# A change to a kernel

A Trainium2 kernel in raw Bass. Each change is traced through the code before it is run; then its result is given, and at the end why.

## The inputs

The reference program's inputs, by name, type and shape:

~~~text
L0_attn_x: float32 [8, 512, 128]
L0_attn_Wq: float32 [4, 128, 128]
L0_attn_bq: float32 [4, 128]
L0_attn_Wk: float32 [4, 128, 128]
L0_attn_bk: float32 [4, 128]
L0_attn_Wv: float32 [4, 128, 128]
L0_attn_bv: float32 [4, 128]
L0_attn_Wo: float32 [4, 128, 128]
L0_attn_bo: float32 [4, 128]
L0_attn_W1: float32 [4, 128, 512]
L0_attn_b1: float32 [4, 512]
L0_attn_W2: float32 [4, 512, 128]
L0_attn_b2: float32 [4, 128]
L0_attn_g1: float32 [4, 128]
L0_attn_be1: float32 [4, 128]
L0_attn_g2: float32 [4, 128]
L0_attn_be2: float32 [4, 128]
L0_attn_gf: float32 [128]
L0_attn_bef: float32 [128]
L0_ffn_router_w: float32 [128, 16]
L0_ffn_router_b: float32 [16]
L0_ffn_w_gate: float32 [16, 128, 176]
L0_ffn_w_up: float32 [16, 128, 176]
L0_ffn_w_down: float32 [16, 176, 128]
L0_ffn_sw_gate: float32 [128, 176]
L0_ffn_sw_up: float32 [128, 176]
L0_ffn_sw_down: float32 [176, 128]
L0_c: float32 [8, 128]
L0_wmod: float32 [128, 768]
~~~

## The kernel

This version passes the check below. Parts that the changes do not touch are left out, as marked.

~~~python
# ... lines 1 to 3 stand in the diff
F32 = mybir.dt.float32
BF16 = mybir.dt.bfloat16
U32 = mybir.dt.uint32
ALU = mybir.AluOpType
ACT = mybir.ActivationFunctionType
AXX = mybir.AxisListType.X
ds = bass.ds
P = 128
B, S, D = 8, 512, 128
L, H, HD, FF = 4, 16, 8, 512
NT = S // P
TILES = B * NT
EV = HD + 1
CW = EV * D
CB = CW // 3
SW = EV * H
FC = FF // P
STEPS = L * B
# ... lines 22 to 27 stand in the diff
    engine.wait_ge(sem, value)
def wait_apart(engine, sem, value, ready, *more):
    waits = ((sem, value),) + more
    for _, value in waits:
        if not isinstance(value, int):
            engine.compute_val(value)
    engine.wait_ge(ready, 1)
    for sem, value in waits:
        wait(engine, sem, value)
def adaln_block_kernel(nc, x, Wq, bq, Wk, bk, Wv, bv, Wo, bo, W1, b1, W2, b2, g1, be1, g2, be2, gf, bef,
                       router_w, router_b, w_gate, w_up, w_down, sw_gate, sw_up, sw_down, c, wmod, out):
    E = router_w.shape[1]
    F = w_gate.shape[2]
    FA, FB = P, F - P
    TOK = B * S
    CAP = -(-5 * 2 * TOK // (4 * E))
    CT = CAP // P
    HC = CAP // 2
    assert CAP % (2 * P) in (0, P) and HC <= 512 and CAP % P == 0
    ROWS = E * CAP
    MODS = 6 * D
    x_v = x.rearrange("b (n p) d -> b p n d", p=P)
    out_v = out.rearrange("b (n p) d -> b p n d", p=P)
    mod_dram = nc.dram_tensor("mod_scratch", [B, MODS], F32, kind="Internal").ap()
    xe_dram = nc.dram_tensor("expert_in_scratch", [ROWS + 2 * TOK, D], F32, kind="Internal").ap()
    ye_dram = nc.dram_tensor("expert_out_scratch", [ROWS, D], F32, kind="Internal").ap()
    xe_tiles = xe_dram[0:ROWS, :].rearrange("(e p j) d -> e p (j d)", e=E, p=P)
    ye_tiles = ye_dram.rearrange("(e p j) d -> e p (j d)", e=E, p=P)
    with ExitStack() as ctx:
        def sb(name, shape, dt=F32):
            return ctx.enter_context(nc.sbuf_tensor(name, shape, dt))
        def sem(name):
            return ctx.enter_context(nc.semaphore(name))
# ... lines 61 to 72 left out
        wo = sb("wo", [P, L, D])
        w1 = sb("w1", [P, L, FF])
        w2 = sb("w2", [P, L, FC, D])
        b1c = sb("b1c", [P, L, FC])
        gains = sb("gains", [P, 4, L, D])
        gfb = sb("gfb", [P, 2, D])
        BR = 1 + 5 * L * D // 32
        assert 2 * E == 32
        bias3 = sb("bias3", [3, BR * 32], BF16)
        bias3_l = bias3[:, 32:].rearrange("r (n l d) -> r n l d", n=5, l=L)
        rb3 = bias3[:, 0:E]
        eps3 = sb("eps3", [3, SW], BF16)
        bias_f = sb("bias_f", [BR, 32])
        bias_parts = sb("bias_parts", [BR, 3, 32], BF16)
        cT = sb("cT", [P, B])
        csT = sb("csT", [P, B])
# ... lines 89 to 91 left out
        mod = sb("mod", [P, B, 6, D])
# ... lines 93 to 107 left out
        room = sb("room", [P, 5 * TILES * E])
# ... lines 109 to 122 left out
        hT = sb("hT", [P, FC, S])
# ... lines 124 to 138 left out
        ps_y = ps[:, 7, :]
        x_loaded = sem("x_loaded")
        row0_loaded = sem("row0_loaded")
# ... lines 142 to 152 stand in the diff
        const_step = sem("const_step")
        setup_step = sem("setup_step")
        c_silu = sem("c_silu")
        mod_ps = sem("mod_ps")
        mod8_ready = sem("mod8_ready")
        bias_ready = sem("bias_ready")
        x_ready = sem("x_ready")
        names = """xs_load w1_load x1s_load
            xt_ps qkv_ps qt_ps cum_ps inter_ps att_t_ps wo_ps h_ps x1t_ps w2_ps
            xt_sb er_ready v_sb qt_sb att_t_sb gelu_done x1t_sb
            qk_ready p_done kvt_done kvm_ready red_done tot_done rden_done att_ready y1_done st1_done mv1_done
            var1_ready norm1_done y2_done st2_done mv2_done var2_ready norm2_done
            kv_ready rstd1_ready shift1_ready less_mean2_ready shift2_ready xg1_done x1_ready rstd2_ready xg2_done""".split()
        (xs_load, w1_load, x1s_load,
         xt_ps, qkv_ps, qt_ps, cum_ps, inter_ps, att_t_ps, wo_ps, h_ps, x1t_ps, w2_ps,
         xt_sb, er_ready, v_sb, qt_sb, att_t_sb, gelu_done, x1t_sb,
         qk_ready, p_done, kvt_done, kvm_ready, red_done, tot_done, rden_done, att_ready, y1_done, st1_done,
         mv1_done, var1_ready, norm1_done, y2_done, st2_done, mv2_done, var2_ready, norm2_done,
         kv_ready, rstd1_ready, shift1_ready, less_mean2_ready, shift2_ready, xg1_done, x1_ready, rstd2_ready, xg2_done) = [sem(n) for n in names]
        out_stored = sem("out_stored")
        def active(i, back):
            return not isinstance(i, int) or 0 <= i // NT - back < STEPS
# ... lines 175 to 184 left out
        def steps(engine, body, head_step, tail_step):
            for j in range(3):
                head_step(j)
            for k in range(-1, 4):
                body(k * NT)
                for j in HEAD[k + 1]:
                    head_step(j)
            with engine.Fori(4 * NT, (STEPS - 1) * NT, NT) as i:
                body(i)
            for k in range(STEPS - 1, STEPS + 3):
                body(k * NT)
                for j in DRAIN[k - STEPS + 1]:
                    tail_step(j)
            for j in range(DRAIN[-1][-1] + 1, B + 3):
                tail_step(j)
# ... lines 200 to 208 left out
        f_xn, g_xn = (room[:, n * S:(n + 1) * S].rearrange("p (n d) -> p n d", n=NT) for n in (1, 2))
        bef_ga = room[:, S:S + B * D].rearrange("p (b d) -> p b d", b=B)
        gh = xs
        rw = sb("rw", [P, E])
        swg = sb("swg", [P, 2, F])
        swd = sb("swd", [P, 2, D])
        sil_a, sil_b, hid_a, hid_b = (hT[:, j, :] for j in range(FC))
        ysh = sb("ysh", [P, NT, D])
        TE = TILES * E
        lg, pr, oh0, oh1, ra = (room[:, n * TE:(n + 1) * TE].rearrange("p (t e) -> p t e", e=E) for n in range(5))
        oh = (oh0, oh1)
        rb = prod[:, S:S + TE].rearrange("p (t e) -> p t e", e=E)
        selb = sb("selb", [P, TILES, E], BF16)
        rmax = sb("rmax", [P, TILES])
        rsum = sb("rsum", [P, TILES])
        vk = [sb(f"vk{k}", [P, TILES]) for k in range(2)]
        first_at = sb("first_at", [P, TILES])
        keep = [sb(f"keep{k}", [P, TILES]) for k in range(2)]
        slot = [sb(f"slot{k}", [P, TILES]) for k in range(2)]
        tmp32 = sb("tmp32", [P, TILES])
        wgt = sb("wgt", [P, 2, TILES])
        scat_u = sb("scat_u", [P, TILES, 2], U32)
# ... lines 231 to 237 stand in the diff
        xes = kv_room[:, 0:2 * CAP].rearrange("p (a c) -> p a c", a=2)
        w2_room = w2[:, :, :, :].rearrange("p l c d -> p (l c d)")
        gains_room = gains[:, :, :, :].rearrange("p g l d -> p (g l d)")
# ... lines 241 to 246 left out
        yg = w1[:, :, :].rearrange("p l f -> p (l f)").rearrange("p (a k d) -> p a k d", a=2, k=2 * NT)
        ymix = kv_room[:, 4 * CAP:4 * CAP + S].rearrange("p (n d) -> p n d", n=NT)
        yout = kv_room[:, 4 * CAP + S:4 * CAP + 3 * S].rearrange("p (a n d) -> p a n d", a=2, n=NT)
        tail_names = """z_stats z_mv z_var z_less_mean z_rstd z_shift z_norm z_scaled f_stats f_mv f_var f_less_mean f_rstd f_shift f_norm f_gain x2_ready gf_ga_ready bef_ga_ready
            x0_shifted g_stats g_mv g_var g_less_mean g_rstd g_shift g_norm g_scaled h_ready gh_done xh_ready
            sw_loaded ht_ps ht_sb lg_ps lg_sb shg_ps sil_done
            hid_done shd_ps ysh_done xsh_done lg_shift lg_exp route_step cnt_ready cnt_ps route_ready xe_zeroed zrow_ready
# ... lines 254 to 256 left out
        q = {n: sem(n) for n in tail_names}
# ... lines 258 to 271 left out
        def rows(engine, body, step=NT, end=TILES):
# ... lines 273 to 282 left out
        def sp_tail(sp):
# ... lines 284 to 286 left out
            with sp.Fori(2, B, 2) as r:
                b = even(r - 2) + 2
                for par in range(2):
                    sp.wait_ge(scat[par], b * 64)
                    sp.dma_start(hs2[:, par, :, :], Hr[:, ds((b + par) * NT, NT), :]).then_inc(hs2_load[par], 16)
            def expert_weights(e, par):
                wait(sp, q["ye_ps"], e - 1)
                for n, w in enumerate((w_gate, w_up)):
                    sp.dma_start(ewg[:, par, n, :], w[ds(e, 1)].rearrange("a k f -> (a k) f")).then_inc(ew_load[par], 16)
                sp.dma_start(ewd[:, par, 0, :], w_down[ds(e, 1), 0:FA, :].rearrange("a k f -> (a k) f")).then_inc(ew_load[par], 16)
                sp.dma_start(ewd[0:FB, par, 1, :], w_down[ds(e, 1), FA:F, :].rearrange("a k f -> (a k) f")).then_inc(ew_load[par], 16)
            def expert_rows(e, par):
                wait(sp, q["xet_ps"], e - 1)
                sp.dma_start(xes[:, par, :], xe_tiles[ds(e, 1)].rearrange("a p c -> (a p) c")).then_inc(xe_load[par], 16)
# ... lines 301 to 322 left out
            sp.wait_ge(q["xe_zeroed"], 16 * E)
# ... lines 324 to 354 left out
        def dve_head_step(dve, j):
            if j > 0:
                b = j - 1
                dve.wait_ge(q["z_norm"], b + 1)
                dve.wait_ge(mod_loaded if b else mod0_loaded, 16 * (B - 1) if b else 16)
                dve.tensor_tensor(X[:, tile_rows(b), :], z_xn[:, :, :], wide(mod[:, b:b + 1, 1, :]), ALU.mult).then_inc(q["z_scaled"], 1)
            if j < B:
                dve.wait_ge(x_loaded if j else row0_loaded, 16 * (B - 1) if j else 16)
                dve_statistics(dve, j, "z", x0, z_st)
            if j > 0:
                dve.wait_ge(q["z_scaled"], j)
                dve.tensor_tensor(X[:, tile_rows(j - 1), :], X[:, tile_rows(j - 1), :], wide(mod[:, j - 1:j, 0, :]), ALU.add
                                  ).then_inc(x_ready, NT)
            if j < B:
                dve_moments(dve, j, "z", z_st, z_mean_var)
# ... lines 370 to 375 left out
        def dve_tail_step(dve, j):
            if 0 <= j - 1 < B:
                b = j - 1
                dve.wait_ge(q["f_norm"], b + 1)
                dve.wait_ge(q["gf_ga_ready"], 1)
                dve.tensor_tensor(X[:, tile_rows(b), :], f_xn[:, :, :], wide(mod[:, b:b + 1, 2, :]), ALU.mult).then_inc(q["f_gain"], 1)
            if j < B:
                dve.wait_ge(x_ready, LAST - TILES + (j + 1) * NT)
                dve_statistics(dve, j, "f", X, f_st)
            if 0 <= j - 1 < B:
                b = j - 1
                dve.wait_ge(q["x0_shifted"], b + 1)
                dve.wait_ge(q["f_gain"], b + 1)
                dve.tensor_tensor(X[:, tile_rows(b), :], X[:, tile_rows(b), :], x0[:, tile_rows(b), :], ALU.add).then_inc(q["x2_ready"], 1)
            if j < B:
                dve_moments(dve, j, "f", f_st, f_mean_var)
            if 0 <= j - 2 < B:
                b = j - 2
                dve.wait_ge(q["g_norm"], b + 1)
                dve.tensor_tensor(Hr[:, tile_rows(b), :], g_xn[:, :, :], wide(mod[:, b:b + 1, 4, :]), ALU.mult).then_inc(q["g_scaled"], 1)
            if 0 <= j - 1 < B:
                b = j - 1
                dve.wait_ge(q["x2_ready"], b + 1)
                dve_statistics(dve, b, "g", X, g_st)
            if 0 <= j - 2 < B:
                b = j - 2
                dve.wait_ge(q["g_scaled"], b + 1)
                dve.tensor_tensor(Hr[:, tile_rows(b), :], Hr[:, tile_rows(b), :], wide(mod[:, b:b + 1, 3, :]), ALU.add).then_inc(q["h_ready"], 1)
            if 0 <= j - 1 < B:
                dve_moments(dve, j - 1, "g", g_st, g_mean_var)
# ... lines 406 to 410 left out
        def shift_input(pool, k):
            if k == 1:
                pool.wait_ge(mod0_loaded, 16)
                pool.wait_ge(mod_loaded, 16 * (B - 1))
# ... lines 415 to 417 left out
                pool.tensor_tensor(mod[:, :, 2, :], mod[:, :, 2, :], gfb[:, 0:1, :].to_broadcast([P, B, D]), ALU.mult
# ... lines 419 to 423 left out
        def act_tail_step(act, j):
# ... lines 425 to 429 left out
            if 0 <= b < B:
                act.wait_ge(q["ht_ps"], b + 1)
                act.activation(hT_all[:, b * S:(b + 1) * S], ps[:, 3, :], ACT.Copy).then_inc(q["ht_sb"], 1)
                act.wait_ge(q["lg_ps"], b + 1)
                act.activation(lg[:, tile_rows(b), :].rearrange("p t e -> p (t e)"), ps[:, 0, 0:NT * E], ACT.Copy).then_inc(q["lg_sb"], 1)
        def pe_tail_step(pe, j):
            b = j - 3
            if not 0 <= b < B:
                return
            if b == 0:
                pe.wait_ge(v_sb, TILES * L)
                pe.wait_ge(p_done, TILES * L)
            pe.wait_ge(q["h_ready"], b + 1)
            wait(pe, q["ht_sb"], b)
            for n in range(NT):
                mm = pe.transpose(ps[:, 3, n * P:(n + 1) * P], Hr[:, b * NT + n, :], ident[:, :])
# ... lines 446 to 448 left out
            for n in range(NT):
                o = ps[:, 0, n * E:(n + 1) * E]
                pe.matmul(o, ones3[:, :], rb3, start=True, stop=False)
                mm = pe.matmul(o, hT_all[:, (b * NT + n) * P:(b * NT + n + 1) * P], rw[:, :], start=False, stop=True)
            mm.then_inc(q["lg_ps"], 1)
        def pool_tail(pool):
            pool.wait_ge(xt_ps, TILES * L)
            pool.wait_ge(q["g_norm"], B)
            def add_h(i):
                wait_apart(pool, q["h_ready"], i // NT + 1, consts_ready, (q["xh_ready"], i // NT))
                pool.tensor_tensor(gh[:, :, :], rows_of(Hr, i), modulation(i, 5), ALU.mult).then_inc(q["gh_done"], 1)
                wait_apart(pool, q["gh_done"], i // NT + 1, consts_ready)
# ... lines 461 to 463 left out
            pool.wait_ge(q["xe_zeroed"], 16 * E)
            def indices(source, b, par, count):
                pool.tensor_copy(idx_s[:, par, :].rearrange("p (t k) -> p t k", k=2),
                                 source[:, ds(b * NT, NT), :]).then_inc(q["idx_ready"], 1)
                wait_apart(pool, q["idx_ready"], count, consts_ready)
# ... lines 469 to 496 left out
        def pe_tail(pe):
            pe.wait_ge(y1_done, TILES * L)
            pe.wait_ge(y2_done, TILES * L)
            pe.wait_ge(q["lg_sb"], B)
            pe.wait_ge(q["ht_sb"], B)
            def gate_up(rhs, weights, halfbank, before, after):
                for bank, (n, lo, rows) in enumerate(((0, 0, FA), (0, FA, FB), (1, 0, FA), (1, FA, FB))):
                    wait_apart(pe, *before[bank], bias_ready)
                    pe.matmul(ps[0:rows, bank, 0:halfbank], weights[:, n, lo:lo + rows], rhs, start=True, stop=True
                              ).then_inc(after[bank], 1)
            def shared(i):
                r = i // NT
                before = ((q["esa_done"], r), (q["esb_done"], r), (q["eha_done"], r), (q["ehb_done"], r))
                gate_up(hT_all[:, ds(first(i) * P, S)], swg, S, before, (q["ga_ps"], q["gb_ps"], q["ua_ps"], q["ub_ps"]))
            def shared_down(i):
# ... lines 512 to 514 left out
                for n in range(NT):
                    o = ps[:, 5, n * P:(n + 1) * P]
                    pe.matmul(o, hid_a[:, n * P:(n + 1) * P], swd[:, 0, :], start=True, stop=False)
                    mm = pe.matmul(o, hid_b[0:FB, n * P:(n + 1) * P], swd[0:FB, 1, :], start=False, stop=True)
# ... lines 519 to 533 left out
            def hidden(e, par, half):
# ... lines 535 to 538 left out
                before = ((q["esa_done"], use), (q["esb_done"], use), (q["eha_done"], use), (q["ehb_done"], use))
# ... lines 540 to 549 left out
            pe.wait_ge(q["ysh_done"], TILES)
# ... lines 551 to 560 left out
        def act_tail(act):
            act.wait_ge(q["lg_shift"], 1)
            act.activation(pr[:, :, :], ra[:, :, :], ACT.Exp).then_inc(q["lg_exp"], 1)
            def rows_9(r):
                act.wait_ge(q["ga_ps"], r + 1)
                wait(act, q["eha_done"], r)
                act.activation(sil_a[:, :], ps[:, 0, :], ACT.Silu).then_inc(q["esa_done"], 1)
                act.wait_ge(q["gb_ps"], r + 1)
                wait(act, q["ehb_done"], r)
                act.activation(sil_b[0:FB, :], ps[0:FB, 1, :], ACT.Silu).then_inc(q["esb_done"], 1)
# ... lines 571 to 576 left out
            def gates(e, half):
# ... lines 578 to 580 left out
                act.activation(esil_a[:, :], ps[:, 0, 0:HC], ACT.Silu).then_inc(q["esa_done"], 1)
                act.wait_ge(q["gb_ps"], use + 1)
                wait(act, q["ehb_done"], use)
                act.activation(esil_b[0:FB, :], ps[0:FB, 1, 0:HC], ACT.Silu).then_inc(q["esb_done"], 1)
            def finish(e, par):
# ... lines 586 to 590 left out
                act.dma_start(ye_tiles[ds(e, 1)].rearrange("a p c -> (a p) c"), yes[:, par, :]).then_inc(ye_store[par], 16)
# ... lines 592 to 601 left out
        def dve_tail(dve):
            done = [0]
            def then(ins):
                done[0] += 1
                ins.then_inc(q["route_step"], 1)
                dve.wait_ge(q["route_step"], done[0])
# ... lines 608 to 665 left out
            def rows_14(i):
# ... lines 667 to 673 left out
                dve.tensor_tensor(hid_b[0:FB, :], sil_b[0:FB, :], ps[0:FB, 3, :], ALU.mult).then_inc(q["ehb_done"], 1)
# ... lines 675 to 680 left out
            def expert(e, par):
                for half in range(2):
                    use = B + 2 * e + half
                    part = slice(half * HC, (half + 1) * HC)
# ... lines 685 to 687 left out
                    dve.tensor_tensor(ehid_a[:, par, part], esil_a[:, :], ps[:, 2, 0:HC], ALU.mult).then_inc(q["eha_done"], 1)
                    dve.wait_ge(q["esb_done"], use + 1)
                    dve.wait_ge(q["ub_ps"], use + 1)
                    dve.tensor_tensor(ehid_b[0:FB, par, part], esil_b[0:FB, :], ps[0:FB, 3, 0:HC], ALU.mult).then_inc(q["ehb_done"], 1)
            experts(dve, expert)
            dve.wait_ge(q["xsh_done"], TILES)
            def rows_15(r):
                b = even(r)
                for par in range(2):
                    base = (b + par) * NT
# ... lines 698 to 702 left out
                    for n in range(NT):
                        dve.wait_ge(q["mix1_done"], b * 4 + par * 4 + n + 1)
                        dve.scalar_tensor_tensor(out=ymix[:, n, :], in0=yg[:, par, 2 * n + 1, :], scalar=wgt[:, 1, ds(base + n, 1)],
# ... lines 706 to 708 left out
                    dve.tensor_tensor(yout[:, par, :, :], ymix[:, :, :], mod[:, ds(b + par, 1), 5, :].to_broadcast([P, NT, D]), ALU.mult
                                      ).then_inc(q["mixg_done"], 1)
                    dve.wait_ge(q["mixg_done"], b + par + 1)
                    dve.tensor_tensor(yout[:, par, :, :], yout[:, par, :, :], X[:, ds(base, NT), :], ALU.add).then_inc(out_ready[par], 1)
# ... lines 713 to 715 left out
        def _(sp):
            sp.dma_start(cT[:, :], c.rearrange("b d -> d b"), allow_slow_non_contiguous=True).then_inc(c_loaded, 16)
            sp.dma_start(wmod_s[:, :], wmod).then_inc(c_loaded, 16)
            sp.dma_start(x0[:, 0:NT, :], x_v[0]).then_inc(row0_loaded, 16)
            for n, w in enumerate((Wq, Wk, Wv)):
                sp.dma_start(wqkv[:, :, n * D:(n + 1) * D], w.rearrange("l k n -> k l n")).then_inc(qkv_loaded, 16)
            for b in range(1, B):
                sp.dma_start(x0[:, b * NT:(b + 1) * NT, :], x_v[b]).then_inc(x_loaded, 16)
# ... lines 724 to 755 stand in the diff
                    row = tile_of(i, 2, 0)
# ... lines 757 to 768 stand in the diff
        def _(pool):
            done = [0]
            def then(ins):
                done[0] += 1
                ins.then_inc(const_step, 1)
                pool.wait_ge(const_step, done[0])
            then(pool.memset(ident[:, :], 0.0))
            pool.affine_select(out=ident[:, :], in_=ident[:, :], compare_op=ALU.not_equal, fill=1.0, base=0,
                               pattern=[[-1, P]], channel_multiplier=1).then_inc(consts_ready, 1)
            then(pool.memset(tri[:, :], 1.0))
            pool.affine_select(out=tri[:, :], in_=tri[:, :], compare_op=ALU.is_ge, fill=0.0, base=0,
                               pattern=[[1, P]], channel_multiplier=-1).then_inc(consts_ready, 1)
            then(pool.memset(tri_before[:, :], 1.0))
            pool.affine_select(out=tri_before[:, :], in_=tri_before[:, :], compare_op=ALU.is_gt, fill=0.0, base=0,
                               pattern=[[1, P]], channel_multiplier=-1).then_inc(consts_ready, 1)
            then(pool.memset(headmask[:, :, :], 1.0))
            then(pool.affine_select(out=headmask[:, :, :], in_=headmask[:, :, :], compare_op=ALU.is_ge, fill=0.0,
# ... lines 786 to 791 stand in the diff
            pool.memset(v1[:, :, HD, :], 1.0).then_inc(consts_ready, 1)
            then(pool.iota(iota_i[:, 0:E], pattern=[[-1, E]], base=E, channel_multiplier=0))
            pool.tensor_copy(rank16[:, :], iota_i[:, 0:E]).then_inc(consts_ready, 1)
            then(pool.iota(iota_i[:, E:2 * E], pattern=[[CAP, E]], base=0, channel_multiplier=0))
# ... lines 796 to 802 stand in the diff
                wait(pool, cum_ps, i + n - 3)
                pool.tensor_tensor(
                    kv[:, n, :].rearrange("p (e h d) -> p e h d", e=EV, h=H),
                    qk[:, n, 1, :].rearrange("p (h d) -> p h d", h=H).unsqueeze(1).to_broadcast([P, EV, H, HD]),
                    v1[:, n, :, :].unsqueeze(3).to_broadcast([P, EV, H, HD]),
# ... lines 808 to 814 stand in the diff
                    if active(i, 1):
                        w, par = i + s - 4, s % 2
                        wait_apart(pool, mv1_done, w + 1, consts_ready)
# ... lines 818 to 822 left out
                        wait_apart(pool, rstd1_ready, w + 1, consts_ready)
# ... lines 824 to 827 left out
                    if s == 2 and active(i, 3):
                        wait_apart(pool, mv2_done, i - 8, consts_ready, (norm2_done, i - 12))
# ... lines 830 to 836 left out
                    if active(i, 1):
                        layer = layer_of(i, 1)
                        wait_apart(pool, norm1_done, w + 1, consts_ready)
                        pool.tensor_tensor(xg1[:, :], xn1[:, par, :], gains[:, 0, ds(layer, 1), :].rearrange("p a d -> p (a d)"), ALU.mult
                                           ).then_inc(xg1_done, 1)
                        wait_apart(pool, xg1_done, w + 1, consts_ready)
                        pool.tensor_tensor(X[:, ds(tile_of(i, 1, s), 1), :].rearrange("p a d -> p (a d)"), xg1[:, :],
                                           gains[:, 1, ds(layer, 1), :].rearrange("p a d -> p (a d)"), ALU.add).then_inc(x1_ready, 1)
                    if s == 3 and active(i, 3):
                        layer = layer_of(i, 3)
                        wait_apart(pool, norm2_done, i - 8, consts_ready)
                        pool.tensor_tensor(xg2[:, :, :], xn2[:, :, :],
                                           gains[:, 2, ds(layer, 1), :].to_broadcast([P, NT, D]), ALU.mult
                                           ).then_inc(xg2_done, 4)
                        wait_apart(pool, xg2_done, i - 8, consts_ready)
                        pool.tensor_tensor(X[:, ds(tile_of(i, 3, 0), NT), :], xg2[:, :, :],
                                           gains[:, 3, ds(layer, 1), :].to_broadcast([P, NT, D]), ALU.add
                                           ).then_inc(x_ready, 4)
            steps(pool, step, lambda j: pool_head_step(pool, j), lambda j: pool_tail_step(pool, j))
            pool_tail(pool)
        @block.tensor
        def _(pe):
            pe.wait_ge(c_silu, 1)
            pe.wait_ge(c_loaded, 32)
# ... lines 861 to 868 stand in the diff
                    pe.wait_ge(bias_ready, 16 * 3)
                wait_apart(pe, v_sb, i + n, bias_ready)
                if n == 0:
                    wait(pe, xt_sb, i + 4)
                layer = layer_of(i, 0)
                pe.matmul(ps_qkv.rearrange("p (n d) -> p n d", n=3), ones3[:, :], bias3_l[:, 0:3, ds(layer, 1), :].rearrange("r n a d -> r n (a d)"), start=True, stop=False)
                pe.matmul(ps_qkv, xT[:, n, :], wqkv[:, ds(layer, 1), :].rearrange("p a c -> p (a c)"), start=False, stop=True
                          ).then_inc(qkv_ps, 1)
            def attend(T, n, t_bank_free):
# ... lines 878 to 887 left out
                mm = pe.matmul(ps_s[:, 0:SW], ones3[:, :], eps3[:, :], start=True, stop=(n == 0))
                if n > 0:
                    wait(pe, kvm_ready, T)
                    mm = pe.matmul(ps_s[:, 0:SW], qT[:, :], kvm[:, :], start=False, stop=True)
                if n < NT - 1:
                    wait(pe, v_sb, T + 1)
                    mm = pe.matmul(ps_s[:, SW:2 * SW], qk[:, n, 1, :], v1[:, n, :, :].rearrange("p e h -> p (e h)"), start=True, stop=True)
                mm.then_inc(inter_ps, 1)
            def att_transpose(u):
                wait(pe, att_ready, u + 1)
                wait(pe, qt_sb, u + 2)
# ... lines 899 to 905 stand in the diff
                pe.matmul(ps_y[:, 2 * D:3 * D], ones3[:, :], bias3_l[:, 3, ds(layer, 1), :].rearrange("r a c -> r (a c)"), start=True, stop=False)
# ... lines 907 to 912 stand in the diff
                for m in range(2):
                    n = 2 * s + m
                    o = ps_y[:, m * D:(m + 1) * D]
                    pe.matmul(o, ones3[:, :], bias3_l[:, 4, ds(layer, 1), :].rearrange("r a c -> r (a c)"), start=True, stop=False)
                    for j in range(FC):
                        mm = pe.matmul(o, hT[:, j, n * P:(n + 1) * P], w2[:, ds(layer, 1), j, :].rearrange("p a c -> p (a c)"),
                                       start=False, stop=(j == FC - 1))
                    mm.then_inc(w2_ps, 1)
            def ffn_in(i, j):
# ... lines 922 to 924 left out
                wait(pe, gelu_done, i - 8 + j)
                pe.matmul(ps_h, w1s[:, j * P:(j + 1) * P], x1T[:, :], start=True, stop=True).then_inc(h_ps, 1)
            def step(i):
                for s in range(2):
                    T = i - 2 + s
                    u = T - 1
                    if s == 1 and active(i, 2):
                        wait(pe, x1s_load, (i - 4) * 4)
                        wait(pe, att_t_sb, (T - 1) if active(i, 1) else TILES * L)
# ... lines 934 to 948 left out
                for s in range(2):
# ... lines 950 to 953 left out
                    if active(i, 0):
                        t_free = (xt_sb, i + 8) if s == 1 and active(i, -1) else (att_t_sb, T - 1)
                        attend(T, s, t_free)
                    if active(i, s == 0):
                        att_last = not active(i, 0)
                        if att_last:
                            wait(pe, att_ready, u + 1)
                            wait(pe, x1t_sb, i - 4)
                            wait(pe, att_t_sb, u)
# ... lines 963 to 969 left out
                    if s == 0 and active(i, -1):
                        wait(pe, xs_load, (i + 8) * 4)
                        if active(i, 1):
                            wait(pe, att_t_sb, u + 1)
                        elif active(i, 0):
                            wait(pe, qt_sb, i + 1)
                        for n in range(NT):
                            mm = pe.transpose(ps_t[:, n * P:(n + 1) * P], xs[:, n, :], ident[:, :])
                        mm.then_inc(xt_ps, 4)
            pe.wait_ge(q["sw_loaded"], 16 * 5)
            steps(pe, step, lambda j: None, lambda j: pe_tail_step(pe, j))
# ... lines 981 to 996 stand in the diff
                act.activation(ex[:, n % 2, :], ps_qkv[:, 0:2 * D], ACT.Exp)
                act.activation(rl[:, n % 2, :], ps_qkv[:, 0:2 * D], ACT.Relu).then_inc(er_ready, 1)
                wait(act, kv_ready, i + n - 3)
                wait(act, inter_ps, i + n - 3)
                act.activation(v1[:, n, 0:HD, :].rearrange("p e h -> p h e"),
                               ps_qkv[:, 2 * D:3 * D].rearrange("p (h e) -> p h e", h=H), ACT.Copy).then_inc(v_sb, 1)
# ... lines 1003 to 1006 left out
            def att_out(u):
                wait(act, att_t_ps, u + 1)
                wait(act, wo_ps, u)
                act.activation(attT[:, :], ps_t[:, 0:P], ACT.Copy).then_inc(att_t_sb, 1)
            def gelu(i, j):
                wait(act, h_ps, i - 8 + j + 1)
                if j == 0:
# ... lines 1014 to 1020 stand in the diff
                wait(act, shift1_ready, w + 1)
                wait(act, xg1_done, w - 1)
# ... lines 1023 to 1030 left out
            def step(i):
# ... lines 1032 to 1065 left out
            steps(act, step, lambda j: act_head_step(act, j), lambda j: act_tail_step(act, j))
            act_tail(act)
        @block.vector
        def _(dve):
            done = [0]
            def then(ins):
# ... lines 1072 to 1077 stand in the diff
                then(last)
            m3 = mod8[:, :].rearrange("b (g m d) -> b g m d", g=2, m=3)
            then(dve.tensor_scalar(m3[:, :, 1, :], m3[:, :, 1, :], 1.0, None, ALU.add))
            then(dve.tensor_scalar(gsign[:, :, :], m3[:, :, 2, :], 0.0, 2.0, ALU.is_ge, ALU.mult))
            then(dve.tensor_scalar(gsign[:, :, :], gsign[:, :, :], -1.0, None, ALU.add))
# ... lines 1083 to 1099 stand in the diff
                wait(dve, kv_ready, i + n - 3)
                dve.scalar_tensor_tensor(out=qk[:, n, :, :].rearrange("p a d -> p (a d)"), in0=ex[:, n % 2, :], scalar=1.0, in1=rl[:, n % 2, :],
                                         op0=ALU.min, op1=ALU.add).then_inc(qk_ready, 1)
            def weigh(T, n):
                wait(dve, cum_ps, T + 1)
                dve.tensor_tensor(prod[:, :].rearrange("p (b e c) -> p b e c", b=3, e=3),
                                  ps_cum.rearrange("p b (e c) -> p b e c", e=3),
                                  qk[:, n, 0, :].unsqueeze(1).unsqueeze(1).to_broadcast([P, 3, 3, D]),
                                  ALU.mult).then_inc(p_done, 1)
            def outputs(T, n):
                wait(dve, inter_ps, T + 1)
                if n == 0:
                    dve.tensor_tensor(kvm[:, :], ps_s[:, SW:2 * SW], headmask[:, :, :].rearrange("p e h -> p (e h)"), ALU.mult).then_inc(kvm_ready, 1)
                elif n < NT - 1:
                    dve.tensor_tensor(kvt[:, :], ps_s[:, SW:2 * SW], headmask[:, :, :].rearrange("p e h -> p (e h)"), ALU.mult).then_inc(kvt_done, 2)
                wait(dve, p_done, T + 1)
                dve.tensor_reduce(red[:, :], prod[:, :].rearrange("p (c d) -> p c d", d=HD), AXX, ALU.add).then_inc(red_done, 1)
# ... lines 1117 to 1120 left out
                dve.tensor_tensor(tot[:, :, :].rearrange("p e h -> p (e h)"), red[:, :], ps_s[:, 0:SW], ALU.add).then_inc(tot_done, 1)
                wait(dve, tot_done, T + 1)
                dve.reciprocal(rden[:, :], tot[:, HD, :]).then_inc(rden_done, 1)
                wait(dve, rden_done, T + 1)
                wait(dve, att_t_ps, T)
                dve.tensor_tensor(att[:, :].rearrange("p (h e) -> p h e", h=H),
                                  tot[:, 0:HD, :].rearrange("p e h -> p h e"),
                                  rden[:, :].unsqueeze(2).to_broadcast([P, H, HD]), ALU.mult).then_inc(att_ready, 1)
            def ffn_residual(i, s, u):
                wait(dve, norm2_done, i - 12)
                for m in range(2):
# ... lines 1132 to 1134 left out
                    dve.tensor_tensor(y2[:, n, :], ps_y[:, m * D:(m + 1) * D],
                                      X[:, ds(tile_of(i, 3, n), 1), :].rearrange("p a d -> p (a d)"), ALU.add).then_inc(y2_done, 1)
            def ffn_stats(i, s):
                for m in range(2):
                    n = 2 * s + m
                    wait(dve, y2_done, i - 12 + n + 1)
                    dve.bn_stats(st2[:, n, :], y2[:, n, :]).then_inc(st2_done, 1)
            def ffn_moments(i, s):
                for m in range(2):
                    n = 2 * s + m
                    wait_apart(dve, st2_done, i - 12 + n + 1, bias_ready)
                    dve.bn_aggr(mv2[:, n, :], st2[:, n, :]).then_inc(mv2_done, 1)
            def att_residual(i, u, back, n, par):
                wait(dve, wo_ps, u + 1)
                wait(dve, norm1_done, u - 1)
                dve.tensor_tensor(y1[:, par, :], ps_y[:, 2 * D:3 * D],
                                  X[:, ds(tile_of(i, back, n), 1), :].rearrange("p a d -> p (a d)"), ALU.add).then_inc(y1_done, 1)
            def att_stats(u, par):
                wait(dve, y1_done, u + 1)
                dve.bn_stats(st1[:, par, :], y1[:, par, :]).then_inc(st1_done, 1)
            def att_moments(u, par):
                wait_apart(dve, st1_done, u + 1, bias_ready)
                dve.bn_aggr(mv1[:, par, :], st1[:, par, :]).then_inc(mv1_done, 1)
            def step(i):
                for s in range(4):
                    back, n = (1, 2 + s) if s < 2 else (0, s - 2)
                    T = i - 2 + s
                    u_back, u_n = (1, 1 + s) if s < 3 else (0, 0)
# ... lines 1163 to 1171 left out
                    if s < 2 and active(i, 3):
                        ffn_residual(i, s, u if active(i, 1) else TILES * L - 1)
# ... lines 1174 to 1177 left out
                    if active(i, u_back):
                        att_stats(u, (s + 1) % 2)
                    if s < 2 and active(i, 3):
# ... lines 1181 to 1187 stand in the diff
def kernel(**inputs):
    import numpy as _np
    import concourse.bacc as _bacc
    from concourse import mybir as _mybir
    from concourse.bass_utils import run_bass_kernel_spmd as _run
    nc = _bacc.Bacc("TRN2", target_bir_lowering=False, num_devices=1)
    arrays, args = {}, []
    for name in _INS:
        a = _np.ascontiguousarray(inputs[name])
        arrays[f"in_{name}_dram"] = a
        args.append(nc.dram_tensor(f"in_{name}_dram", a.shape, _mybir.dt.from_np(a.dtype), kind="ExternalInput").ap())
    for i, (shape, dtype) in enumerate(_OUTS):
        dt = _mybir.dt.from_np(_np.dtype(dtype))
        args.append(nc.dram_tensor(f"out_{i}_dram", shape, dt, kind="ExternalOutput").ap())
# ... lines 1202 to 1205 left out
~~~

## The check

Each version is built for the chip and then run in the instruction-level simulator with its race detector on. The run must end, and the outputs must be finite and agree with the reference within bounds. A version can fail by a data race, a semaphore race, a deadlock, NaN or inf, wrong values, a read of memory that it has not written, or a refusal by the build. The simulator fills memory that was never written with NaN and refuses most reads of bytes that still belong to an earlier tile.

## Change 1, to the kernel above

~~~diff
--- before.py
+++ after.py
@@ -1,3 +1,4 @@
+import numpy as np
 import concourse.bass as bass
 from concourse import mybir
 from contextlib import ExitStack
@@ -22,6 +23,14 @@
 LN_EPS, ATT_EPS = 1e-5, 1e-6
 NB = 3 * D
 BIAS = NB + 2 * D
+def bf16_parts(value):
+    parts, rest = [], np.float32(value)
+    for _ in range(3):
+        bits = rest.view(np.uint32)
+        part = np.uint32((int(bits) + 0x7FFF + ((int(bits) >> 16) & 1)) & 0xFFFF0000).view(np.float32)
+        parts.append(float(part))
+        rest = np.float32(rest - part)
+    return parts
 def wait(engine, sem, value):
     if isinstance(value, int) and value <= 0:
         return
@@ -142,11 +151,11 @@
         mod0_loaded = sem("mod0_loaded")
         c_loaded = sem("c_loaded")
         par_loaded = sem("par_loaded")
+        w12_loaded = sem("w12_loaded")
         bias_loaded = sem("bias_loaded")
         b1_loaded = sem("b1_loaded")
         qkv_loaded = sem("qkv_loaded")
         bias_split = sem("bias_split")
-        eps_ready = sem("eps_ready")
         mod_stored = sem("mod_stored")
         mod_loaded = sem("mod_loaded")
         consts_ready = sem("consts_ready")
@@ -231,7 +240,7 @@
         gath_u = sb("gath_u", [P, TILES, 2], U32)
         idx_s = sb("idx_s", [P, 2, 2 * NT], U32)
         hs2 = sb("hs2", [P, 2, NT, D])
-        zrow = hT[:, :, :].rearrange("p c t -> p (c t)")[:, 0:CT * D]
+        zrow = room[:, 3 * S:3 * S + CT * D]
         ewg = sb("ewg", [P, 2, 2, F])
         ewd = sb("ewd", [P, 2, 2, D])
         kv_room = kv[:, :, :].rearrange("p n c -> p (n c)")
@@ -724,32 +733,43 @@
             sp.wait_ge(mod8_ready, 1)
             sp.dma_start(mod_dram, mod8[:, :]).then_inc(mod_stored, 16)
             sp.wait_ge(mod_stored, 16)
-            for b in range(B):
-                sp.dma_start(mod[:, b, :, :].rearrange("p m d -> p (m d)"),
-                             mod_dram[b:b + 1, :].to_broadcast([P, MODS])).then_inc(mod_loaded if b else mod0_loaded, 16)
+            sp.dma_start(mod[:, 0, :, :].rearrange("p m d -> p (m d)"), mod_dram[0:1, :].to_broadcast([P, MODS])
+                         ).then_inc(mod0_loaded, 16)
             sp.wait_ge(bias_split, 3)
             for r in range(3):
                 sp.dma_start(bias3[r:r + 1, :], bias_parts[:, r, :]).then_inc(bias_ready, 16)
-            sp.dma_start(wo[:, :, :], Wo.rearrange("l k n -> k l n")).then_inc(par_loaded, 16)
-            for n, g in enumerate((g1, be1, g2, be2)):
-                sp.dma_start(gains[:, n, :, :].rearrange("p l d -> p (l d)"),
-                             g.rearrange("(a l) d -> a (l d)", a=1).to_broadcast([P, L * D])).then_inc(par_loaded, 16)
-            for n, g in enumerate((gf, bef)):
-                sp.dma_start(gfb[:, n, :], g.rearrange("(a d) -> a d", a=1).to_broadcast([P, D])).then_inc(par_loaded, 16)
-            sp.dma_start(w1[:, :, :], W1.rearrange("l k n -> k l n")).then_inc(par_loaded, 16)
-            sp.dma_start(w2[:, :, :, :].rearrange("p l c n -> p (l c) n"),
-                         W2.rearrange("l (c p) n -> p (l c) n", p=P)).then_inc(par_loaded, 16)
-            sp.dma_start(rw[:, :], router_w).then_inc(q["sw_loaded"], 16)
-            for n, w in enumerate((sw_gate, sw_up)):
-                sp.dma_start(swg[:, n, :], w).then_inc(q["sw_loaded"], 16)
-            sp.dma_start(swd[:, 0, :], sw_down[0:FA, :]).then_inc(q["sw_loaded"], 16)
-            sp.dma_start(swd[0:FB, 1, :], sw_down[FA:F, :]).then_inc(q["sw_loaded"], 16)
+            for b in range(1, B):
+                sp.dma_start(mod[:, b, :, :].rearrange("p m d -> p (m d)"), mod_dram[b:b + 1, :].to_broadcast([P, MODS])
+                             ).then_inc(mod_loaded, 16)
+            def first_loads(k):
+                if k == -1:
+                    sp.dma_start(wo[:, :, :], Wo.rearrange("l k n -> k l n")).then_inc(par_loaded, 16)
+                    for n, g in enumerate((g1, be1, g2, be2)):
+                        sp.dma_start(gains[:, n, :, :].rearrange("p l d -> p (l d)"),
+                                     g.rearrange("(a l) d -> a (l d)", a=1).to_broadcast([P, L * D])).then_inc(par_loaded, 16)
+                    for n, g in enumerate((gf, bef)):
+                        sp.dma_start(gfb[:, n, :], g.rearrange("(a d) -> a d", a=1).to_broadcast([P, D])).then_inc(par_loaded, 16)
+                if k == 0:
+                    sp.dma_start(w1[:, :, :], W1.rearrange("l k n -> k l n")).then_inc(w12_loaded, 16)
+                    sp.dma_start(w2[:, :, :, :].rearrange("p l c n -> p (l c) n"),
+                                 W2.rearrange("l (c p) n -> p (l c) n", p=P)).then_inc(w12_loaded, 16)
+                    sp.dma_start(rw[:, :], router_w).then_inc(q["sw_loaded"], 16)
+                    for n, w in enumerate((sw_gate, sw_up)):
+                        sp.dma_start(swg[:, n, :], w).then_inc(q["sw_loaded"], 16)
+                    sp.dma_start(swd[:, 0, :], sw_down[0:FA, :]).then_inc(q["sw_loaded"], 16)
+                    sp.dma_start(swd[0:FB, 1, :], sw_down[FA:F, :]).then_inc(q["sw_loaded"], 16)
+                if k >= 0:
+                    sp.wait_ge(q["zrow_ready"], 1)
+                    for e in range(k * E // NT, (k + 1) * E // NT):
+                        sp.dma_start(xe_tiles[e], zrow[:, :]).then_inc(q["xe_zeroed"], 16)
             def step(i):
                 if active(i, -1):
                     wait_apart(sp, x_ready, i + 8, mod_stored)
                     wait(sp, xt_ps, i + 4)
                     row = tile_of(i, -1, 0)
                     sp.dma_start(xs[:, :, :], X[:, ds(row, NT), :]).then_inc(xs_load, 16)
+                if isinstance(i, int) and i < NT * NT:
+                    first_loads(i // NT)
                 if active(i, 2):
                     wait_apart(sp, x1_ready, i - 4, mod_stored)
                     wait(sp, x1t_ps, i - 8)
@@ -757,12 +777,9 @@
                     sp.dma_start(x1s[:, :, :], X[:, ds(row, NT), :]).then_inc(x1s_load, 16)
                     wait(sp, h_ps, i - 8)
                     if isinstance(i, int) and i == 2 * NT:
-                        sp.wait_ge(par_loaded, 16 * 9)
+                        sp.wait_ge(w12_loaded, 16 * 2)
                     sp.dma_start(w1s[:, :], w1[:, ds(layer_of(i, 2), 1), :].rearrange("p a f -> p (a f)")
                                  ).then_inc(w1_load, 16)
-            sp.wait_ge(q["zrow_ready"], 1)
-            with sp.Fori(0, E) as e:
-                sp.dma_start(xe_tiles[ds(e, 1)].rearrange("a p c -> (a p) c"), zrow[:, :]).then_inc(q["xe_zeroed"], 16)
             steps(sp, step, lambda j: None, lambda j: None)
             sp_tail(sp)
         @block.gpsimd
@@ -786,6 +803,13 @@
                                     base=0, pattern=[[0, EV], [-HD, H]], channel_multiplier=1))
             pool.affine_select(out=headmask[:, :, :], in_=headmask[:, :, :], compare_op=ALU.is_ge, fill=0.0,
                                base=HD - 1, pattern=[[0, EV], [HD, H]], channel_multiplier=-1).then_inc(consts_ready, 1)
+            lead, middle, last = bf16_parts(ATT_EPS)
+            then(pool.memset(eps3[:, :], lead))
+            for r, part in ((1, middle), (2, last)):
+                then(pool.affine_select(out=eps3[:, :], in_=eps3[:, :], compare_op=ALU.is_gt, fill=part, base=r,
+                                        pattern=[[0, SW]], channel_multiplier=-1))
+            pool.affine_select(out=eps3[:, :], in_=eps3[:, :], compare_op=ALU.is_ge, fill=0.0, base=-HD * H,
+                               pattern=[[1, SW]], channel_multiplier=0).then_inc(consts_ready, 1)
             pool.memset(halfneg[:, :], -0.5).then_inc(consts_ready, 1)
             pool.memset(ones3[:, :], 1.0).then_inc(consts_ready, 1)
             pool.memset(ones_bf[:, :], 1.0).then_inc(consts_ready, 1)
@@ -796,7 +820,7 @@
             pool.tensor_copy(expert_base[:, :], iota_i[:, E:2 * E]).then_inc(consts_ready, 1)
             then(pool.iota(iota_i[:, 32:64], pattern=[[P, TILES]], base=ROWS, channel_multiplier=1))
             pool.tensor_copy(trash[:, :], iota_i[:, 32:64]).then_inc(consts_ready, 1)
-            pool.wait_ge(consts_ready, 11)
+            pool.wait_ge(consts_ready, 12)
             def outer(i, n):
                 wait(pool, qk_ready, i + n + 1)
                 wait(pool, v_sb, i + n + 1)
@@ -808,7 +832,7 @@
                     ALU.mult).then_inc(kv_ready, 1)
             def step(i):
                 if isinstance(i, int) and i == NT:
-                    pool.wait_ge(par_loaded, 16 * 9)
+                    pool.wait_ge(par_loaded, 16 * 7)
                 if isinstance(i, int) and NT <= i < 4 * NT:
                     shift_input(pool, i // NT)
                 for s in range(4):
@@ -861,8 +885,7 @@
             for n in range(2):
                 mm = pe.matmul(ps[0:B, n, 0:NB], csT[:, :], wmod_s[:, n * NB:(n + 1) * NB], start=True, stop=True)
             mm.then_inc(mod_ps, 1)
-            pe.wait_ge(consts_ready, 11)
-            pe.wait_ge(eps_ready, 1)
+            pe.wait_ge(consts_ready, 12)
             def qkv(i, n):
                 if isinstance(i, int) and i == 0 and n == 0:
                     pe.wait_ge(qkv_loaded, 16 * 3)
@@ -899,7 +922,7 @@
                 pe.transpose(ps_t[:, 0:P], att[:, :], ident[:, :]).then_inc(att_t_ps, 1)
             def project(i, u, back):
                 if isinstance(u, int) and u == 0:
-                    pe.wait_ge(par_loaded, 16 * 9)
+                    pe.wait_ge(par_loaded, 16 * 7)
                 wait_apart(pe, att_t_sb, u + 1, bias_ready)
                 wait(pe, y1_done, u)
                 layer = layer_of(i, back)
@@ -907,6 +930,8 @@
                 pe.matmul(ps_y[:, 2 * D:3 * D], attT[:, :], wo[:, ds(layer, 1), :].rearrange("p a c -> p (a c)"), start=False, stop=True
                           ).then_inc(wo_ps, 1)
             def ffn_out(i, s, u):
+                if isinstance(i, int) and i == 3 * NT and s == 0:
+                    pe.wait_ge(w12_loaded, 16 * 2)
                 layer = layer_of(i, 3)
                 wait_apart(pe, gelu_done, i - 8, bias_ready, (y1_done, min(u, TILES * L) if isinstance(u, int) else u),
                            (y2_done, i - 12 + 2 * s))
@@ -981,16 +1006,16 @@
             pe_tail(pe)
         @block.scalar
         def _(act):
+            act.wait_ge(c_loaded, 32)
+            act.activation(csT[:, :], cT[:, :], ACT.Silu).then_inc(c_silu, 1)
             act.dma_start(bias_f[0:1, 0:E], router_b.rearrange("(a d) -> a d", a=1)).then_inc(bias_loaded, 16)
             rows_each = L * D // 32
             for n, v in enumerate((bq, bk, bv, bo, b2)):
                 act.dma_start(bias_f[1 + n * rows_each:1 + (n + 1) * rows_each, :], v.rearrange("l (a d) -> (l a) d", d=32)
                               ).then_inc(bias_loaded, 16)
-            act.wait_ge(c_loaded, 32)
-            act.activation(csT[:, :], cT[:, :], ACT.Silu).then_inc(c_silu, 1)
             act.dma_start(b1c[:, :, :].rearrange("p l c -> p (l c)"), b1.rearrange("l (c p) -> p (l c)", p=P),
                           allow_slow_non_contiguous=True).then_inc(b1_loaded, 16)
-            act.wait_ge(consts_ready, 11)
+            act.wait_ge(consts_ready, 12)
             def qkv_out(i, n):
                 wait(act, qkv_ps, i + n + 1)
                 wait(act, qk_ready, i + n - 1)
@@ -1014,7 +1039,6 @@
                     wait(act, w2_ps, i - 8)
                     if isinstance(i, int) and i == 2 * NT:
                         act.wait_ge(b1_loaded, 16)
-                        act.wait_ge(q["xe_zeroed"], 16 * E)
                 layer = layer_of(i, 2)
                 act.activation(hT[:, j, :], ps_h, ACT.Gelu, bias=b1c[:, ds(layer, 1), j]).then_inc(gelu_done, 1)
             def norm1(w, par):
@@ -1072,6 +1096,7 @@
                 done[0] += 1
                 ins.then_inc(setup_step, 1)
                 dve.wait_ge(setup_step, done[0])
+            dve_head_step(dve, 0)
             dve.wait_ge(mod_ps, 1)
             for n in range(2):
                 last = dve.tensor_copy(mod8[:, n * NB:(n + 1) * NB], ps[0:B, n, 0:NB])
@@ -1083,17 +1108,14 @@
             then(dve.tensor_tensor(m3[:, :, 2, :], m3[:, :, 2, :], gsign[:, :, :], ALU.mult))
             dve.scalar_tensor_tensor(out=m3[:, :, 2, :], in0=m3[:, :, 2, :], scalar=0.25, in1=gsign[:, :, :],
                                      op0=ALU.max, op1=ALU.mult).then_inc(mod8_ready, 1)
-            then(dve.memset(bias_f[0:1, E:2 * E], ATT_EPS))
+            dve.memset(zrow[:, :], 0.0).then_inc(q["zrow_ready"], 1)
+            then(dve.memset(bias_f[0:1, E:2 * E], 0.0))
             dve.wait_ge(bias_loaded, 16 * 6)
             for r in range(3):
                 dve.tensor_copy(bias_parts[:, r, :], bias_f[:, :]).then_inc(bias_split, 1)
                 dve.wait_ge(bias_split, r + 1)
                 if r < 2:
                     then(dve.tensor_tensor(bias_f[:, :], bias_f[:, :], bias_parts[:, r, :], ALU.subtract))
-            then(dve.memset(eps3[:, :], 0.0))
-            dve.wait_ge(bias_ready, 16 * 3)
-            dve.tensor_copy(eps3[:, HD * H:], bias3[:, E:2 * E]).then_inc(eps_ready, 1)
-            dve.memset(zrow[:, :], 0.0).then_inc(q["zrow_ready"], 1)
             def feature_map(i, n):
                 wait(dve, er_ready, i + n + 1)
                 wait(dve, inter_ps, i + n - 3)
@@ -1181,7 +1203,7 @@
                         ffn_moments(i, s)
                     if active(i, u_back):
                         att_moments(u, (s + 1) % 2)
-            steps(dve, step, lambda j: dve_head_step(dve, j), lambda j: dve_tail_step(dve, j))
+            steps(dve, step, lambda j: dve_head_step(dve, j) if j else None, lambda j: dve_tail_step(dve, j))
             dve_tail(dve)
 _INS = ['L0_attn_x', 'L0_attn_Wq', 'L0_attn_bq', 'L0_attn_Wk', 'L0_attn_bk', 'L0_attn_Wv', 'L0_attn_bv', 'L0_attn_Wo', 'L0_attn_bo', 'L0_attn_W1', 'L0_attn_b1', 'L0_attn_W2', 'L0_attn_b2', 'L0_attn_g1', 'L0_attn_be1', 'L0_attn_g2', 'L0_attn_be2', 'L0_attn_gf', 'L0_attn_bef', 'L0_ffn_router_w', 'L0_ffn_router_b', 'L0_ffn_w_gate', 'L0_ffn_w_up', 'L0_ffn_w_down', 'L0_ffn_sw_gate', 'L0_ffn_sw_up', 'L0_ffn_sw_down', 'L0_c', 'L0_wmod']
 _OUTS = [((8, 512, 128), 'float32')]
~~~

### Trace

1. The diff, hunk by hunk.
- H1: adds the numpy import.
- H2: adds `bf16_parts`, a host-side split into three bf16 values.
- H3: adds `w12_loaded`, removes `eps_ready`.
- H4: `zrow` moves from `hT` to `room[:, 3*S:3*S+CT*D]`.
- H5: SP loads mod row 0, then the bias3 rows, then mod rows 1..7. `first_loads(k)` holds the wo/gains/gfb loads (k=-1), the w1/w2/rw/swg/swd loads (k=0), and the zero stores (k>=0). It is called inside SP `step`.
- H6: SP's w1s wait becomes `w12_loaded`; the zero-store loop before `steps` goes.
- H7, H8, H10: Pool builds `eps3`; the `consts_ready` target goes from 11 to 12.
- H9, H11: `par_loaded` target goes from 9 to 7 DMAs.
- H12: PE `ffn_out` waits `w12_loaded` at i=12.
- H13: ACT issues csT before its bias DMAs.
- H14: ACT's `xe_zeroed` wait goes.
- H15 to H17: DVE runs `dve_head_step(dve, 0)` first, zeroes `zrow` before the bias split, and drops its eps3 lines.

2. Constants. `lead` fills all three rows. With base=r and channel_multiplier=-1, the select keeps r-p>0. For r=1, rows 1 and 2 become `middle`; for r=2, row 2 becomes `last`. The final select keeps columns c-128>=0 and zeroes 0..127. The three rows sum to ATT_EPS in columns 128..143, as the old copy through bias3 gave. Successive writes pass through `then`, which waits. One increment is added and the targets rise by one: 11+1=12 for Pool, PE and ACT. `eps_ready` has its setter and its PE wait both removed. Sound.

3. Load counts. `par_loaded` now covers wo (1), gains (4), gfb (2), which is 7, so 16*7 fits. `w12_loaded` covers two DMAs, 16*2. `mod_loaded` still gets 7*16, matching `16 * (B - 1)`. `bias_ready` gets 48. `xe_zeroed` gets four stores per k for k=0..3, sixteen in all, equal to E.

4. `zrow` extents. E=16 (from `2 * E == 32`), TOK=4096, CAP=640, CT=5, so `zrow` is columns 1536..2175 of a 2560-column room. f_xn is 512..1023, g_xn 1024..1535, bef_ga 512..1535, all below. oh1 is 1536..2047 and ra 2048..2559, so both overlap `zrow`. They are written in `dve_tail`. Does a wait on `xe_zeroed` precede those writes on DVE? The printed lines have such waits only in SP's and Pool's tails; lines 608 to 665 are left out. So this is a possible unordered pair, far apart in time. It stays open as a secondary matter.

5. What is SP's first trip now? `steps` gives SP empty head steps, then body(-4). `active(-4, -1)` gives -1+1=0, true. SP waits `x_ready` >= 4 and `mod_stored`; `wait(sp, xt_ps, i + 4)` has value 0 and returns. SP issues xs, and `xs_load` reaches 16. Then i=-4 < 16, so `first_loads(-1)` issues wo, gains and gfb. `active(-4, 2)` is false.
Can `x_ready` reach 4? DVE's head step 0 waits `row0_loaded`, issued early; the mod path needs `mod_ps` from PE, which PE issues in its setup before `steps`. Head step 1 adds NT once z_norm and mod0 arrive. Nothing there depends on the moved loads.

6. SP's second trip, i=0. `active(0, -1)` gives 0+1=1, true. SP runs, in this order:
`wait_apart(sp, x_ready, i + 8, mod_stored)` -> x_ready >= 8;
`wait(sp, xt_ps, i + 4)` -> xt_ps >= 4, a positive integer, so a real wait;
the xs DMA;
then `first_loads(0)`, which alone issues rw, swg (two) and swd (two), each adding 16 to `q["sw_loaded"]`.
So the five `sw_loaded` DMAs stand behind xt_ps >= 4.

7. Who raises `xt_ps`? The printed setter is `mm.then_inc(xt_ps, 4)` in PE's `step`, under `if s == 0 and active(i, -1)`. It fires for i=-4, 0, ..., 120, which is 32 times, giving 128. That equals TILES*L=32*4, the total `pool_tail` waits for, so no hidden setter is needed to make up the count.

8. When does PE run step(-4)? At body indentation of PE's block, after `def step` and before the schedule, stand
`pe.wait_ge(q["sw_loaded"], 16 * 5)`
`steps(pe, step, lambda j: None, lambda j: pe_tail_step(pe, j))`.
No hunk touches either line. PE therefore waits for `sw_loaded` >= 80 before its first `step`. At that moment SP has issued none of those five DMAs, so the value is 0.

9. Is there another issue of `sw_loaded`? The diff removes the five early issues from SP's prologue and adds five in the `k == 0` arm. ACT's prologue issues only the bias and b1 loads. PE needs exactly 5*16, and the old loads accounted for all five. No other source exists in the printed code, and each of the five buffers has only this load.

10. Following the cycle: PE holds at sw_loaded >= 80; step(-4)'s transposes never run; xt_ps stays 0; SP holds at xt_ps >= 4 in step(0); first_loads(0) is never reached; sw_loaded stays 0. Engine instruction streams run their waits in program order, so nothing gets past. The cycle holds on every schedule.

11. Is another failure met before this stop? Pool's `par_loaded` wait at i=4 has its loads already issued at k=-1. DVE's zrow memset precedes the zero stores through `zrow_ready`, though those stores are not reached either. The early head step 0 on DVE keeps its x0 wait. The csT reorder on ACT keeps `c_loaded` >= 32. The csT write and matmul are ordered by `c_silu`. z_xn's declaration is left out, so an overlap with `zrow` cannot be judged, but f_xn and g_xn starting at n=1 leave columns 0..511 free for it.

12. Weighing. The possible oh1/ra overlap belongs to `dve_tail`, which is never executed. The certain fault is the ring between PE's unchanged `sw_loaded` wait before `steps` and SP's issue of those loads behind `xt_ps` >= 4. The forecast is that the run stops with PE and SP waiting on each other, and the other engines starving after them.

Verdict before the run: it deadlocks (chance of passing: 3 in 100).

### Result

The version deadlocked.

~~~text
DeadlockException: Deadlock detected!
simulate(): machine quiescent with 16 timeline(s) still parked — deadlock:
  Core 0: SP waits for PE, PE waits for SP.
  The program has branches, so an instruction said to be still to come may never run.
  Core 0: SP is stuck at I-93 (DMACo
~~~

## Trying a fix

Steps 6, 8 and 10 found it: the message's cycle, SP waits for PE and PE waits for SP, is PE's `sw_loaded` wait against SP's `xt_ps` wait. The text is cut at SP's I-93. The PE wait belongs in `pe_tail_step`, before `rw` is read; step 4's open pair gets a DVE wait.

~~~diff
--- before.py
+++ after.py
@@ -447,4 +447,5 @@
                 return
             if b == 0:
+                pe.wait_ge(q["sw_loaded"], 16 * 5)
                 pe.wait_ge(v_sb, TILES * L)
                 pe.wait_ge(p_done, TILES * L)
@@ -610,4 +611,5 @@
             finish(E - 1, 1)
         def dve_tail(dve):
+            dve.wait_ge(q["xe_zeroed"], 16 * E)
             done = [0]
             def then(ins):
@@ -1002,5 +1004,4 @@
                             mm = pe.transpose(ps_t[:, n * P:(n + 1) * P], xs[:, n, :], ident[:, :])
                         mm.then_inc(xt_ps, 4)
-            pe.wait_ge(q["sw_loaded"], 16 * 5)
             steps(pe, step, lambda j: None, lambda j: pe_tail_step(pe, j))
             pe_tail(pe)
~~~

PE can now run step(-4) and raise `xt_ps` to 4, so SP reaches `first_loads(0)`. The PE wait for 80 still precedes the reads of `rw`, `swg` and `swd`. DVE now waits for all 16 zero stores, a count of 256, before its tail writes `oh1` and `ra` over `zrow`. The stores depend on nothing in the tail. The remaining risk is an owner of `room` or a moved load's reader in left-out lines. Chance of passing: 83 in 100.

The patched version passed the check.

The run confirms that the three hunks together pass; it was not run on a chip. Moving the `sw_loaded` wait cures the cycle and keeps the loads ahead of their readers. The need of the DVE wait on `xe_zeroed` is not proven: a wait that orders the stores before `oh1` and `ra` may stand in the left-out lines of `dve_tail`. Another place to mend is SP: the five loads could move to the k=-1 arm.

## Why change 1 failed

The rule comes from the code: each engine meets its waits in program order, so a wait must not stand before work on the same engine that the increment it waits for depends on. In the passing kernel the five loads stood before SP's `steps`, which protected PE's early wait.

A chip would hang too (not run); the Trainium skill's page on debugging hangs lists unsatisfiable semaphore waits as a cause.

The trace in hindsight. The forecast was right, by the right cause. Steps 6 and 8 decided it, and step 10 closed the ring. Recounted: 5 loads times 16 is 80; `xt_ps` is raised on 32 trips by 4, giving 128; `zrow` spans columns 1536 to 2175.

Step 4 left a doubt about `oh1` and `ra`, resting on left-out lines of `dve_tail`. The patched version adds a DVE wait there and passed, so the doubt is covered. Step 11's doubt about `z_xn` also rested on a left-out declaration; the patched version passed with the race detector on and showed no fault there.

To carry over. When loads move from an engine's prologue into its loop, find every wait on their semaphore. Check that no such wait comes before an increment that the loop needs, directly or through other engines, to reach the loads.
